# A change to a kernel

A Trainium2 kernel in raw Bass for eight cores. Each change is traced through the code before it is run; then its result is given, and at the end why.

## The reference

~~~python
import numpy as np
import jax
import jax.numpy as jnp
def _softmax(x, axis=-1):
    return jax.nn.softmax(x, axis=axis)
def _gelu(x):
    return jax.nn.gelu(x, approximate=True)
def _silu(x):
    return jax.nn.silu(x)
def _sigmoid(x):
    return jax.nn.sigmoid(x)
def _layernorm(x, axis=-1, eps=1e-5):
    m = jnp.mean(x, axis=axis, keepdims=True)
    v = jnp.var(x, axis=axis, keepdims=True)
    return (x - m) / jnp.sqrt(v + eps)
def _scatter_add(tgt, idx, src, axis=0):
    return tgt.at[idx].add(src)
def _segment_sum(src, seg, n):
    return jax.ops.segment_sum(src, seg, n)
kernel_name = 'mk_prb_d1_jaxref_2048_fada21'
def setup_inputs(seed: int = 0):
    np.random.seed(seed)
    _w = jnp.asarray
    def _L0_attn_setup():
        import jax, jax.numpy as jnp
        import numpy as np
        H = 2048
        I = 4096
        N = 128
        HEADS = 64
        P = 64
        K = 4
        CHUNK = 256
        DT_MIN, DT_MAX = (0.0, 100.0)
        EPS = 1e-05
        def segsum(x):
            T = x.shape[-1]
            cs = jnp.cumsum(x, axis=-1)
            d = cs[..., :, None] - cs[..., None, :]
            mask = jnp.tril(jnp.ones((T, T), dtype=bool))
            return jnp.where(mask, d, -jnp.inf)
        key = jax.random.key(seed)
        ks = jax.random.split(key, 8)
        return {'hidden_states': jax.random.normal(ks[0], (2, 4096, H), jnp.float32), 'in_proj_w': jax.random.normal(ks[1], (2 * (I + N) + HEADS, H), jnp.float32) * 0.02, 'conv_w': jax.random.normal(ks[2], (I + 2 * N, 1, K), jnp.float32) * 0.2, 'conv_b': jax.random.normal(ks[3], (I + 2 * N,), jnp.float32) * 0.02, 'dt_bias': jax.random.uniform(ks[4], (HEADS,), jnp.float32), 'A_log': jnp.log(jax.random.uniform(ks[5], (HEADS,), jnp.float32, 1.0, 16.0)), 'D': jnp.ones((HEADS,), jnp.float32), 'norm_w': jnp.ones((I,), jnp.float32), 'out_proj_w': jax.random.normal(ks[6], (H, I), jnp.float32) * 0.02}
    _L0_attn_in = _L0_attn_setup()
    def _L0_ffn_setup():
        import jax, jax.numpy as jnp
        import numpy as np
        D = 2048
        H_TOTAL = 8192
        E = 8
        K = 2
        HE = H_TOTAL // E
        B, S = (2, 2048)
        key = jax.random.key(seed)
        ks = jax.random.split(key, 8)
        scale_up = 1.0 / np.sqrt(D)
        scale_dn = 1.0 / np.sqrt(HE)
        return {'x': jax.random.normal(ks[0], (B, S, D), dtype=jnp.float32), 'Wg1': jax.random.normal(ks[1], (E, D), dtype=jnp.float32) * 0.02, 'Wg2': jax.random.normal(ks[2], (E, E), dtype=jnp.float32) * 0.2, 'Wup': jax.random.uniform(ks[3], (E, HE, D), dtype=jnp.float32, minval=-scale_up, maxval=scale_up), 'bup': jax.random.uniform(ks[4], (E, HE), dtype=jnp.float32, minval=-scale_up, maxval=scale_up), 'Wdown': jax.random.uniform(ks[5], (E, D, HE), dtype=jnp.float32, minval=-scale_dn, maxval=scale_dn), 'bdown': jax.random.uniform(ks[6], (E, D), dtype=jnp.float32, minval=-scale_dn, maxval=scale_dn)}
    _L0_ffn_in = _L0_ffn_setup()
    _d = {
        "L0_attn_hidden_states": _L0_attn_in["hidden_states"],
        "L0_attn_in_proj_w": _L0_attn_in["in_proj_w"],
        "L0_attn_conv_w": _L0_attn_in["conv_w"],
        "L0_attn_conv_b": _L0_attn_in["conv_b"],
        "L0_attn_dt_bias": _L0_attn_in["dt_bias"],
        "L0_attn_A_log": _L0_attn_in["A_log"],
        "L0_attn_D": _L0_attn_in["D"],
        "L0_attn_norm_w": _L0_attn_in["norm_w"],
        "L0_attn_out_proj_w": _L0_attn_in["out_proj_w"],
        "L0_ffn_Wg1": _L0_ffn_in["Wg1"],
        "L0_ffn_Wg2": _L0_ffn_in["Wg2"],
        "L0_ffn_Wup": _L0_ffn_in["Wup"],
        "L0_ffn_bup": _L0_ffn_in["bup"],
        "L0_ffn_Wdown": _L0_ffn_in["Wdown"],
        "L0_ffn_bdown": _L0_ffn_in["bdown"],
    }
    _x0 = _d["L0_attn_hidden_states"]
    _d["L0_attn_hidden_states"] = jax.random.normal(jax.random.fold_in(jax.random.key(seed), 1), (8, 2048, 2048), dtype=_x0.dtype)
    del _x0
    return _d
def reference(L0_attn_hidden_states, L0_attn_in_proj_w, L0_attn_conv_w, L0_attn_conv_b, L0_attn_dt_bias, L0_attn_A_log, L0_attn_D, L0_attn_norm_w, L0_attn_out_proj_w, L0_ffn_Wg1, L0_ffn_Wg2, L0_ffn_Wup, L0_ffn_bup, L0_ffn_Wdown, L0_ffn_bdown):
    def _L0_attn_ref(hidden_states, in_proj_w, conv_w, conv_b, dt_bias, A_log, D, norm_w, out_proj_w):
        import jax, jax.numpy as jnp
        import numpy as np
        H = 2048
        I = 4096
        N = 128
        HEADS = 64
        P = 64
        K = 4
        CHUNK = 256
        DT_MIN, DT_MAX = (0.0, 100.0)
        EPS = 1e-05
        def segsum(x):
            T = x.shape[-1]
            cs = jnp.cumsum(x, axis=-1)
            d = cs[..., :, None] - cs[..., None, :]
            mask = jnp.tril(jnp.ones((T, T), dtype=bool))
            return jnp.where(mask, d, -jnp.inf)
        b, l, _ = hidden_states.shape
        zxbcdt = hidden_states @ in_proj_w.T
        z, xBC, dt = jnp.split(zxbcdt, [I, I + (I + 2 * N)], axis=-1)
        conv = jax.lax.conv_general_dilated(xBC.transpose(0, 2, 1), conv_w, (1,), [(K - 1, 0)], dimension_numbers=('NCH', 'OIH', 'NCH'), feature_group_count=I + 2 * N)
        xBC = jax.nn.silu((conv + conv_b[None, :, None]).transpose(0, 2, 1))
        x, B, C = jnp.split(xBC, [I, I + N], axis=-1)
        A = -jnp.exp(A_log)
        dt = jnp.clip(jax.nn.softplus(dt + dt_bias), DT_MIN, DT_MAX)
        X = x.reshape(b, l, HEADS, P) * dt[..., None]
        Adt = dt * A
        c = l // CHUNK
        Xc = X.reshape(b, c, CHUNK, HEADS, P)
        Bc = B.reshape(b, c, CHUNK, N)
        Cc = C.reshape(b, c, CHUNK, N)
        Ac = Adt.reshape(b, c, CHUNK, HEADS).transpose(0, 3, 1, 2)
        A_cum = jnp.cumsum(Ac, axis=-1)
        L = jnp.exp(segsum(Ac))
        Y_diag = jnp.einsum('bcln,bcsn,bhcls,bcshp->bclhp', Cc, Bc, L, Xc)
        decay_states = jnp.exp(A_cum[..., -1:] - A_cum)
        states = jnp.einsum('bcln,bhcl,bclhp->bchpn', Bc, decay_states, Xc)
        states = jnp.concatenate([jnp.zeros_like(states[:, :1]), states], axis=1)
        chunk_A = jnp.pad(A_cum[..., -1], ((0, 0), (0, 0), (1, 0)))
        decay_chunk = jnp.exp(segsum(chunk_A))
        new_states = jnp.einsum('bhzc,bchpn->bzhpn', decay_chunk, states)
        prev_states = new_states[:, :-1]
        Y_off = jnp.einsum('bcln,bchpn,bhcl->bclhp', Cc, prev_states, jnp.exp(A_cum))
        y = (Y_diag + Y_off).reshape(b, l, HEADS, P)
        y = y + x.reshape(b, l, HEADS, P) * D[None, None, :, None]
        y = y.reshape(b, l, I)
        yf = y.astype(jnp.float32)
        yf = yf * jax.lax.rsqrt(jnp.mean(yf * yf, axis=-1, keepdims=True) + EPS)
        yf = yf * jax.nn.silu(z.astype(jnp.float32))
        y = (norm_w * yf).astype(hidden_states.dtype)
        return y @ out_proj_w.T
    def _L0_ffn_ref(x, Wg1, Wg2, Wup, bup, Wdown, bdown):
        import jax, jax.numpy as jnp
        import numpy as np
        D = 2048
        H_TOTAL = 8192
        E = 8
        K = 2
        HE = H_TOTAL // E
        B, S = (2, 2048)
        Bd, Sd, Dd = x.shape
        T = Bd * Sd
        xt = x.reshape(T, Dd)
        logits = jnp.tanh(xt @ Wg1.T) @ Wg2.T
        _, top_idx = jax.lax.top_k(logits, K)
        top_logits = jnp.take_along_axis(logits, top_idx, axis=1)
        top_scores = jax.nn.softmax(top_logits.astype(jnp.float32), axis=1).astype(logits.dtype)
        rows = jnp.arange(T)[:, None]
        scores = jnp.zeros_like(logits).at[rows, top_idx].set(top_scores)
        up = jnp.einsum('td,ehd->teh', xt, Wup) + bup
        h = jax.nn.silu(up)
        down = jnp.einsum('teh,eoh->teo', h, Wdown) + bdown
        out = jnp.einsum('te,teo->to', scores, down)
        return out.reshape(Bd, Sd, Dd)
    x = L0_attn_hidden_states
    xn = _layernorm(x, axis=-1)
    x = x + _L0_attn_ref(xn, L0_attn_in_proj_w, L0_attn_conv_w, L0_attn_conv_b, L0_attn_dt_bias, L0_attn_A_log, L0_attn_D, L0_attn_norm_w, L0_attn_out_proj_w) + _L0_ffn_ref(xn, L0_ffn_Wg1, L0_ffn_Wg2, L0_ffn_Wup, L0_ffn_bup, L0_ffn_Wdown, L0_ffn_bdown)
    return x
~~~

## The kernel

This version passes the check below. Parts that the changes do not touch are left out, as marked.

~~~python
import contextlib
import numpy as np
import concourse.bass as bass
import concourse.mybir as mybir
from concourse.bass_utils import run_bass_kernel_spmd
F32 = mybir.dt.float32
BF16 = mybir.dt.bfloat16
I32 = mybir.dt.int32
AF = mybir.ActivationFunctionType
ALU = mybir.AluOpType
AX = mybir.AxisListType
T = 2048
# ... lines 13 to 19 left out
CH = 128
NCH = T // CH
EXP = 8
HE = 1024
KT = D // 128
NTT = T // 128
HT = T // 2
# ... lines 27 to 30 left out
WROW = KT * HE
NHALF = 68
# ... lines 33 to 38 stand in the diff
        self.at = {name: k + 1 for k, name in enumerate(names)}
    def __call__(self, i, name):
        return i * self.n + self.at[name]
class Kernel:
# ... lines 43 to 45 left out
    def sem(self, name):
        return self.stack.enter_context(self.nc.semaphore(name))
# ... lines 48 to 51 left out
    def sb(self, name, shape, dt, scope=None, side=None):
        st = scope if scope is not None else self.stack
        if side is None:
            return st.enter_context(self.nc.sbuf_tensor(name, list(shape), dt))
        return st.enter_context(self.nc.sbuf_tensor(name, list(shape), dt, side=side))
    def build(self):
        nc = self.nc
        self.x_h = self.din("x", [T, D])
        self.wz_h = self.din("wz", [8, 128, KT * 512])
# ... lines 61 to 79 left out
        self.negHE_h = self.din("negHE", [24, 8 * CH])
        self.one3_h = self.din("one3", [3, CH])
# ... lines 82 to 84 left out
        self.xg_h = self.dint("xg", [32, 2, 128, 8 * 128], BF16)
        self.scoh_h = self.dint("scoh", [128, 128], BF16)
        self.csA_h = self.dint("csA", [NCH, 3, NH, CH], BF16)
        self.csB_h = self.dint("csB", [NCH, NH, 3, CH], BF16)
# ... lines 89 to 92 left out
        self.wob_h = self.dint("wob", [3, 128, 32 * 512], BF16)
        self.ygt_h = self.dint("ygt", [NCH, 128, I4], BF16)
# ... lines 95 to 103 stand in the diff
        self.bup = self.sb("bup16", [16, HE], BF16)
        self.wi = self.sb("wi", [128, NBLK], I32)
# ... lines 106 to 109 left out
        self.pall = self.stack.enter_context(nc.psum_tensor("psumAll", [128, 4096], F32))
        self.pb = [self.pall[:, i * 512:(i + 1) * 512] for i in range(8)]
        self.s_wz = [self.sem(f"wz_loaded{b}") for b in range(2)]
# ... lines 113 to 122 left out
        self.wz = [self.early[:, b * KT * 512:(b + 1) * KT * 512] for b in range(2)]
# ... lines 124 to 134 left out
        self.ya0, self.yb0 = [self.late[:, I4 + b * D:I4 + (b + 1) * D] for b in range(2)]
# ... lines 136 to 150 left out
        self.gg = [carve(256, True) for b in range(2)]
# ... lines 152 to 167 left out
        self.s_x = [self.sem(f"xc_loaded{b}") for b in range(2)]
        self.s_zl = [self.sem(f"z_loaded{b}") for b in range(3)]
        self.s_hd = [self.sem(f"hd_loaded{b}") for b in range(2)]
        self.s_xst = [self.sem(f"x_stored{b}") for b in range(2)]
# ... lines 172 to 181 left out
        fs, c = divmod(k, NCH)
# ... lines 183 to 186 left out
        fs, c = divmod(k, NCH)
# ... lines 188 to 190 left out
        fs, cq = divmod(g, 4)
# ... lines 192 to 196 left out
        fs, c = divmod(k, NCH)
# ... lines 198 to 200 left out
    def gather_rows(self, e, last, t, ya, yb):
        b = t % 2
        for y, sem, c in ((ya, self.s_ya[b], t), (yb, self.s_yb[b], NTT + t)):
            e.indirect_dma_start(y, None, self.ys_h,
                                 bass.IndirectOffsetOnAxis(self.sli[:, c:c + 1], 0),
                                 bounds_check=last, oob_is_err=False).then_inc(sem, 16)
    def load_h(self, e, b):
        e.dma_start(self.hd[b % 2], self.ht_h[b]).then_inc(self.s_hd[b % 2], 16)
    def phase1(self):
# ... lines 210 to 216 left out
        wz, s_wz = self.wz, self.s_wz
# ... lines 218 to 226 left out
        s_x = [self.sem(f"x_loaded{b}") for b in range(3)]
# ... lines 228 to 243 left out
        s_zm = self.sem("za_matmul")
# ... lines 245 to 345 left out
        def scalar(e):
            def lnexp(t):
                e.wait_ge(s_st, t + 1)
                e.activation(lnst[:, t * 8 + 2:t * 8 + 3], lnst[:, t * 8 + 1:t * 8 + 2], AF.Ln,
                             bias=epsc[:, :]).then_inc(s_ln, 1)
                e.wait_ge(s_ln, t + 1)
                e.activation(lnst[:, t * 8 + 3:t * 8 + 4], lnst[:, t * 8 + 2:t * 8 + 3], AF.Exp,
                             scale=-0.5).then_inc(s_rs, 1)
            def apply(t):
# ... lines 355 to 357 left out
                e.activation(xnf[t % 2][:, :], xt[t % 3][:, :], AF.Identity,
                             scale=lnst[:, t * 8 + 3:t * 8 + 4],
                             bias=lnst[:, t * 8 + 4:t * 8 + 5]).then_inc(s_ap, 1)
# ... lines 361 to 441 left out
    def phase2(self):
        nc, pb, pall = self.nc, self.pb, self.pall
# ... lines 444 to 447 left out
        cacc = [self.sb(f"cacc{b}", [128, HT], F32, st) for b in range(2)]
        xs = [self.sb(f"xs{b}", [128, HT], BF16, st) for b in range(2)]
        xgst = [self.sb(f"xgst{b}", [128, HT], BF16, st) for b in range(2)]
# ... lines 451 to 490 left out
        s_set = self.sem("p2_set")
# ... lines 492 to 498 left out
        s_xst = self.s_xst
        s_r = self.sem("route_dve")
        s_ra = self.sem("route_act")
# ... lines 502 to 570 left out
        users = [job for n in range(NHALF) for job in mid(n) + post(n) if job[0] != "u"]
# ... lines 572 to 585 left out
        def set_user_before(n):
            for m in range(n - 1, -1, -1):
                if conv_set(m) == conv_set(n):
                    return m
# ... lines 590 to 595 stand in the diff
        def sync(e):
            e.dma_start(convw[:, :], self.convw_h).then_inc(s_k, 16)
# ... lines 598 to 610 left out
            for n in range(NHALF):
                j, hf = divmod(n, 2)
# ... lines 613 to 619 stand in the diff
                    e.dma_start(self.scoh_h, scoT).then_inc(s_sco, 16)
                if n == 16:
                    e.wait_ge(s_ra, ra(0, "ds"))
# ... lines 623 to 633 left out
                if n == PRE:
# ... lines 635 to 645 left out
                    for b in range(2):
                        e.wait_ge(s_xst[b], 16 * 4)
# ... lines 648 to 712 left out
        def tensor(e):
# ... lines 714 to 804 left out
            for n in range(NHALF):
                j, hf = divmod(n, 2)
# ... lines 807 to 827 left out
        def scalar(e):
            def tap3(n):
# ... lines 830 to 833 left out
                e.activation(cacc[n % 2][:, :], half_psum(n), AF.Copy,
                             scale=convw[:, j * 4 + 3:j * 4 + 4]).then_inc(s_ct, 1)
            def silu(n):
# ... lines 837 to 840 left out
                dst = self.bct[:, n * HT:(n + 1) * HT] if n < 4 else xs[n % 2][:, :]
                e.activation(dst, cacc[n % 2][:, :], AF.Silu, bias=convb[:, j:j + 1]
                             ).then_inc(s_xs, 1)
            def evict(n):
                i = tr_index(n)
                e.wait_ge(s_tr, i + 1)
                if n < 2:
# ... lines 848 to 856 stand in the diff
                dst = self.csA_h if name[0] == "A" else self.csB_h
                nb_ = int(name[1])
                for c2 in range(2):
                    for i3 in range(3):
                        src = spl[b][c2 * 64:(c2 + 1) * 64, i3 * 512:(i3 + 1) * 512].rearrange(
                            "h (r l) -> h r l", r=4)
                        rows = dst[8 * nb_ + c2:8 * nb_ + 8:2]
# ... lines 864 to 888 left out
            e.activation(l1, l1p, AF.Tanh).then_inc(s_ra, 1)
            e.wait_ge(s_k, 128)
            for n in range(NHALF):
# ... lines 892 to 898 left out
                if n == 2:
                    e.activation(ab, uu, AF.Abs).then_inc(s_ra, 1)
                    e.wait_ge(s_ra, ra(0, "abs"))
                    e.activation(ab, ab, AF.Exp, scale=-1.0).then_inc(s_ra, 1)
                    e.wait_ge(s_ra, ra(0, "exp"))
                    e.wait_ge(s_set, 4)
                    e.activation(ab, ab, AF.Ln, bias=self.onec).then_inc(s_ra, 1)
                    e.activation(eA, alog, AF.Exp).then_inc(s_ra, 1)
                if n == 3:
                    e.wait_ge(s_r, r(0, "dif"))
                    e.activation(th, dif, AF.Tanh, scale=0.5).then_inc(s_ra, 1)
                if n == 10:
                    e.wait_ge(s_r, r(0, "lm"))
                    e.activation(lnd, lnd, AF.Ln).then_inc(s_ra, 1)
                if n == 17:
                    e.wait_ge(s_r, r(0, "dsx"))
                    e.activation(by_group(ea), from_heads(csS), AF.Exp).then_inc(s_ra, 1)
                    e.activation(by_group(gx), from_heads(clS), AF.Exp).then_inc(s_ra, 1)
                    e.activation(dsx, dsx, AF.Exp).then_inc(s_ra, 1)
                for job in post(n):
                    run(job)
# ... lines 920 to 928 stand in the diff
                e.wait_ge(s_r, r(0, name))
            def conv(n):
                j, hf = divmod(n, 2)
                cb, ps, hl = cacc[n % 2], half_psum(n), halo[j % 2]
                e.wait_ge(s_ct, n + 1)
                if hf == 0:
                    e.tensor_copy(hl[:, 0:3], ps[:, HT - 3:HT]).then_inc(s_hl, 1)
                for kk in (2, 1, 0):
# ... lines 937 to 939 left out
                    if hf == 1:
                        e.wait_ge(s_hl, 4 * j + s)
                        e.scalar_tensor_tensor(
                            cb[:, 0:s], hl[:, 3 - s:3], convw[:, j * 4 + kk:j * 4 + kk + 1],
                            cb[:, 0:s], ALU.mult, ALU.add).then_inc(s_hl, 1)
                    if hf == 1 and kk == 0:
                        e.wait_ge(s_hl, 4 * j + 4)
                    e.scalar_tensor_tensor(
                        cb[:, s:HT], ps[:, 0:HT - s], convw[:, j * 4 + kk:j * 4 + kk + 1],
                        cb[:, s:HT], ALU.mult, ALU.add).then_inc(s_cd, 1)
# ... lines 950 to 970 left out
            def top_two():
# ... lines 972 to 978 left out
                e.tensor_tensor(v, ge, cst[:, C_DESC:C_DESC + 128], ALU.mult).then_inc(s_r, 1)
# ... lines 980 to 1069 left out
            def slot_blocks():
                bio = cst[:, C_BIO:C_BIO + NBLK + 1]
                e.tensor_scalar(sdiv, slf, 1.0 / 128, None, ALU.mult).then_inc(s_r, 1)
# ... lines 1073 to 1082 left out
                e.tensor_scalar(vals[:, :, 0:NBLK], oh39, cst[:, C_PIX:C_PIX + 1], None,
                                ALU.mult).then_inc(s_r, 1)
# ... lines 1085 to 1103 left out
            def expert_bias():
# ... lines 1105 to 1110 left out
                e.scalar_tensor_tensor(self.bup[:, :], buph, cst[0:16, C_LOM:C_LOM + 1], bupf,
                                       ALU.mult, ALU.add).then_inc(s_r, 1)
            def step_sizes():
                e.wait_ge(s_ra, ra(0, "eA"))
# ... lines 1115 to 1118 left out
                e.scalar_tensor_tensor(heads(aa), heads(dt), -1.0, bm(eA, NCH),
                                       ALU.mult, ALU.mult).then_inc(s_r, 1)
                e.tensor_scalar(lnd, dt, 1e-37, None, ALU.max).then_inc(s_r, 1)
            e.memset(ones16, 1.0).then_inc(s_set, 1)
# ... lines 1123 to 1128 stand in the diff
            def gate_u(u):
                b, h = divmod(u, 2)
# ... lines 1131 to 1133 left out
                e.scalar_tensor_tensor(h16[b % 2][:, h * 512:(h + 1) * 512], ut[h], 1.0,
                                       pb[5 + h][:, :], ALU.add, ALU.mult).then_inc(s_uh, 1)
            e.wait_ge(s_k, 128)
            logits_in()
            for n in range(NHALF):
# ... lines 1139 to 1168 left out
                if n == 18:
                    e.wait_ge(s_ra, ra(0, "ds"))
# ... lines 1171 to 1183 left out
    def phase3(self):
        nc, pb, pall = self.nc, self.pb, self.pall
        st = contextlib.ExitStack()
        btok = self.btok
        ea, gg, w16, dl, dr, xc = self.ea, self.gg, self.w16, self.dl, self.dr, self.xc
        hd, z16, zt, y, sq = self.hd, self.z16, self.zt, self.y, self.sq
        s_dl, s_dr, s_x, s_zl, s_hd = self.s_dl, self.s_dr, self.s_x, self.s_zl, self.s_hd
        wz = [self.late, self.sb("wzs1", [128, KT * 512], BF16, st)]
        dfx = [self.sb(f"dfx{b}", [128, 512], BF16, st) for b in range(2)]
        P32 = self.sb("P32", [128, 512], F32, st)
        P16 = [self.sb(f"P16_{b}", [128, 512], BF16, st) for b in range(2)]
        Gm = self.sb("Gm", [128, NCH * CH], BF16, st)
        XD = [self.sb(f"XD{b}", [128, 512], BF16, st) for b in range(2)]
        yst = [self.sb(f"yst{b}", [128, 512], BF16, st) for b in range(4)]
        ygs = [self.sb(f"ygs{b}", [128, 512], BF16, st) for b in range(3)]
        Mt = [self.sb(f"Mt{b}", [128, 1024], BF16, st) for b in range(3)]
        Xd = [self.sb(f"Xd{b}", [128, 512], BF16, st) for b in range(2)]
        yg = [self.sb(f"yg{b}", [128, 512], BF16, st) for b in range(2)]
# ... lines 1202 to 1208 stand in the diff
        s_zt = self.sem("z_tanh")
        s_zs = self.sem("z_gated")
        s_yo = self.sem("yoff_matmul")
        s_st = self.sem("state_matmul")
        s_yd = self.sem("ydiag_matmul")
# ... lines 1214 to 1216 left out
        s_df = self.sem("skip_factors")
        s_xD = self.sem("XD_done")
        s_pg = self.sem("state_decayed")
        s_pa = self.sem("state_added")
        s_p16 = self.sem("state_cast")
        s_y = self.sem("y_done")
        s_yg = self.sem("y_gated")
# ... lines 1224 to 1226 left out
        s_ygst = [self.sem(f"ygT_stored{b}") for b in range(3)]
        s_dn = self.sem("down_matmul")
        s_de = self.sem("down_evicted")
        s_ys = [self.sem(f"rows_stored{b}") for b in range(4)]
# ... lines 1231 to 1237 stand in the diff
            if k < NZ0:
                w = NZ0 - D0
                return range(DQ * (k - D0) // w, DQ * (k - D0 + 1) // w)
            w = D1 - NZ0
            return range(DQ + (NDU - DQ) * (k - NZ0) // w,
                         DQ + (NDU - DQ) * (k - NZ0 + 1) // w)
# ... lines 1244 to 1246 left out
        def n_state(k):
            return (k // NCH) * (NCH - 1) + k % NCH
# ... lines 1249 to 1252 left out
        def hq(x, k):
            fs, c = divmod(k, NCH)
            return x[fs % 2][:, c * 8:c * 8 + 8].unsqueeze(2).broadcast_to([128, 8, PP])
        def hq4(x, k):
            fs, c = divmod(k, NCH)
            return x[fs % 2][:, c * 8:c * 8 + 8].rearrange("p (j h) -> p j h", j=4).unsqueeze(
                3).broadcast_to([128, 4, 2, PP])
        def bth(x):
# ... lines 1261 to 1267 stand in the diff
            ring += [("d", n) for n in d1 + d2]
            if k >= 1:
                ring.append(("t", k - 1))
        ring.append(("t", NI - 1))
# ... lines 1272 to 1282 left out
        def sync(e):
            def store_y(k):
                fs, c = divmod(k, NCH)
                e.wait_ge(s_ye, 4 * (k + 1))
                e.dma_start(self.ygt_h[c, :, fs * 512:(fs + 1) * 512], ygs[k % 3][:, :]
                            ).then_inc(s_ygst[k % 3], 16)
            def store_rows(n):
                b, u = divmod(n, 4)
                e.wait_ge(s_de, n + 1)
                e.dma_start(self.ys_h[b * 128:(b + 1) * 128, u * 512:(u + 1) * 512],
                            yst[n % 4][:, :]).then_inc(s_ys[n % 4], 16)
            for b in range(2):
                e.wait_ge(self.s_xst[b], 16 * 32)
            for k in range(NI):
                fs, c = divmod(k, NCH)
                if k % 4 == 0 and k + 4 < NI:
                    if k >= 4:
                        e.wait_ge(s_yd, k)
# ... lines 1301 to 1305 left out
                if k + 2 < NZ0:
                    if k >= 1:
                        e.wait_ge(s_yg, k)
# ... lines 1309 to 1315 left out
                if k == D1:
                    store_rows(NDU - 1)
                if k >= 2:
                    store_y(k - 2)
                if k == LATE:
                    e.wait_ge(s_zm, 5 * NCH)
                    for b in range(3):
                        e.wait_ge(s_ygst[b], 16 * len(range(b, 7 * NCH + 1, 3)))
                    e.dma_start(self.ygc0, self.ygt_h[0]).then_inc(self.s_ygc[0], 16)
            store_y(NI - 2)
            store_y(NI - 1)
            for b in range(3):
                e.wait_ge(s_ygst[b], 16 * len(range(b, NI, 3)))
            for b in range(4):
                e.wait_ge(s_ys[b], 16 * (NDU // 4))
        def pool(e):
            row = e.alloc_register("last_expert_row3")
# ... lines 1333 to 1361 stand in the diff
                        e.wait_ge(s_dn, n)
# ... lines 1363 to 1366 left out
                if k % NCH == 0 and 3 <= k // NCH <= 6:
                    fs = k // NCH + 1
                    e.wait_ge(s_zm, NCH * (fs - 3))
                    e.dma_start(wz[fs % 2][:, :], self.wz_h[fs]).then_inc(self.s_wz[fs % 2], 16)
                if 40 <= k < 112 and k % 3 == 0:
                    n = (k - 40) // 3
                    o, q = divmod(n, 8)
# ... lines 1374 to 1389 stand in the diff
                    e.wait_ge(s_gm, c)
                e.matmul(pb[0][:, 0:128], self.bct[:, c * CH:(c + 1) * CH],
                         self.bct[:, T + c * CH:T + (c + 1) * CH],
                         start=True, stop=True).then_inc(s_g, 1)
            def decay(k):
                e.wait_ge(s_dl[k % 4], 16 * (k // 4 + 1))
                e.wait_ge(s_dr[k % 3], 16 * (k // 3 + 1))
                if k >= 1:
                    e.wait_ge(s_ex, k)
# ... lines 1399 to 1401 left out
                m.then_inc(s_dm, 1)
            def zgroup(k):
                fs, c = divmod(k, NCH)
                n = k - NZ0
                e.wait_ge(self.s_wz[fs % 2], 16 * (fs // 2 + 1))
# ... lines 1407 to 1412 left out
                m.then_inc(s_zm, 1)
            def yoff(k):
                c = k % NCH
                i = n_off(k)
                e.wait_ge(s_p16, i + 1)
# ... lines 1418 to 1429 left out
            def ydiag(k):
                e.wait_ge(s_m, k + 1)
                e.wait_ge(s_x[(k // 4) % 2], 16 * (k // 8 + 1))
                e.wait_ge(s_xD, k + 1)
# ... lines 1434 to 1455 left out
            def ygt(k):
                e.wait_ge(s_yg, k + 1)
# ... lines 1458 to 1467 left out
            for k in range(NI):
# ... lines 1469 to 1481 left out
                if NZ0 <= k + 1 < NI:
# ... lines 1483 to 1487 left out
            ygt(NI - 1)
        def scalar(e):
            def tanh_z(k):
                n = k - NZ0
                e.wait_ge(s_zm, n + 1)
                if n >= 2:
                    e.wait_ge(s_zs, n - 1)
                e.activation(zt[n % 2], pb[0][:, :], AF.Tanh, scale=0.5
                             ).then_inc(s_zt, 1)
            def square(k):
# ... lines 1498 to 1500 left out
                    e.wait_ge(s_sq, k)
# ... lines 1502 to 1511 stand in the diff
                if i >= 2:
                    e.wait_ge(s_yo, i - 1)
                e.activation(P16[i % 2][:, :], P32[:, :], AF.Copy).then_inc(s_p16, 1)
            def evict_down(n):
                e.wait_ge(s_dn, n + 1)
                if n >= 4:
                    e.wait_ge(s_ys[n % 4], 16 * (n // 4))
                e.activation(yst[n % 4][:, :], ring_bank(("d", n))[:, :], AF.Copy, scale=0.5
                             ).then_inc(s_de, 1)
            def evict_ygt(k):
# ... lines 1522 to 1528 left out
                for j in range(4):
                    e.activation(ygs[k % 3][:, j * 128:(j + 1) * 128],
                                 pv[:, j * 128:(j + 1) * 128], AF.Copy,
                                 scale=self.nwcol[:, fs * 4 + j:fs * 4 + j + 1]
                                 ).then_inc(s_ye, 1)
            dexp(0)
            for k in range(NI):
                d1, d2 = first_downs(k)
                if k == 1:
                    for b in range(2):
                        e.wait_ge(self.s_xst[b], 16 * 32)
# ... lines 1540 to 1543 left out
                if k + 3 < NI:
# ... lines 1545 to 1555 left out
            evict_ygt(NI - 1)
        def vector(e):
            def skip_factors(fs):
                if fs == 0:
                    e.wait_ge(self.s_dc, 16)
                if fs >= 2:
                    e.wait_ge(s_xD, NCH * (fs - 1))
# ... lines 1563 to 1572 stand in the diff
                                ALU.mult).then_inc(s_gm, 1)
            def mask(k):
                c = k % NCH
                mt = Mt[k % 3][:, :].rearrange("p (h l) -> p h l", h=8)
                e.wait_ge(s_ex, k + 1)
                e.wait_ge(s_gm, min(k, NCH - 1) + 1)
                e.tensor_tensor(mt, mt, Gm[:, c * CH:(c + 1) * CH].unsqueeze(1)
                                .broadcast_to([128, 8, CH]), ALU.mult).then_inc(s_m, 1)
            def xdec(k):
                i = n_state(k)
                e.wait_ge(s_x[(k // 4) % 2], 16 * (k // 8 + 1))
                e.wait_ge(self.s_cst[(k // NCH) % 2], 48 * (k // (2 * NCH) + 1))
                if i >= 2:
                    e.wait_ge(s_st, i - 1)
                e.tensor_tensor(Xd[i % 2][:, :].rearrange("p (j h q) -> p j h q", j=4, h=2),
                                x_item(k).rearrange("p j (h q) -> p j h q", h=2),
                                hq4(w16, k), ALU.mult).then_inc(s_xd, 1)
            def gate_z(k):
                n = k - NZ0
                e.wait_ge(s_zt, n + 1)
                e.wait_ge(s_yg, k - 2)
                e.scalar_tensor_tensor(z16[k % 3], zt[n % 2], 1.0, pb[0][:, :],
                                       ALU.add, ALU.mult).then_inc(s_zs, 1)
            def scale_off(k):
                i = n_off(k)
                e.wait_ge(s_yo, i + 1)
                if k >= 2:
                    e.wait_ge(s_sq, k - 1)
# ... lines 1601 to 1609 stand in the diff
                                    ).then_inc(s_pa, 1)
                else:
                    if i >= 1:
                        e.wait_ge(s_p16, i)
                    e.tensor_copy(P32[:, :], pb[4][:, :]).then_inc(s_pa, 1)
            def add_y(k):
                yb = y[k % 2]
                e.wait_ge(s_yd, k + 1)
# ... lines 1618 to 1620 left out
                else:
                    if k >= 2:
                        e.wait_ge(s_sq, k - 1)
                        e.wait_ge(s_yg, k - 1)
                    e.tensor_copy(yb, pb[5][:, :]).then_inc(s_y, 1)
            def gate_y(k):
# ... lines 1627 to 1630 left out
                    e.wait_ge(s_zl[k % 3], 16 * (k // 3 + 1))
                if k >= 2:
# ... lines 1633 to 1652 stand in the diff
                    gram_mask(k + 1)
                if c < NCH - 1:
                    add_state(k)
                if k + 1 < NI and (k + 1) % NCH < NCH - 1:
                    xdec(k + 1)
                add_y(k)
# ... lines 1659 to 1664 stand in the diff
            block.tensor(tensor)
            block.vector(vector)
# ... lines 1667 to 1670 left out
    def phase4(self):
# ... lines 1672 to 1674 left out
        ygc = [self.ygc0, self.sb("ygc1", [128, I4], BF16, st)[:, :], self.bct[:, :]]
        acc = [self.sb(f"acc{b}", [128, D], F32, st) for b in range(3)]
        ya = [self.ya0, self.sb("ya1", [128, D], BF16, st)[:, :]]
        yb = [self.yb0, self.sb("yb1", [128, D], BF16, st)[:, :]]
# ... lines 1679 to 1684 left out
        s_ra = self.sem("rms_act")
        s_yg, s_ya, s_yb = self.s_ygc, self.s_ya, self.s_yb
        s_x = [self.sem(f"xres_loaded{b}") for b in range(3)]
# ... lines 1688 to 1690 left out
        s_om = self.sem("out_matmul")
# ... lines 1692 to 1700 left out
        def sync(e):
            def load(t):
                e.wait_ge(s_om, place[(t - 3, 3)] + 1)
                e.dma_start(ygc[t % 3], self.ygt_h[t]).then_inc(s_yg[t % 3], 16)
# ... lines 1705 to 1715 stand in the diff
            for t in range(NTT):
                e.wait_ge(s_of, place[(t, 3)] + 1)
# ... lines 1718 to 1723 left out
        def pool(e):
# ... lines 1725 to 1727 left out
            def rows(t):
                if t >= 2:
                    e.wait_ge(s_ad, 2 * (t - 1))
                self.gather_rows(e, last, t, ya[t % 2], yb[t % 2])
# ... lines 1732 to 1745 stand in the diff
                ab = acc[t % 3]
                e.wait_ge(s_x[t % 3], 16 * (t // 3 + 1))
# ... lines 1748 to 1754 left out
                e.scalar_tensor_tensor(ab[:, :], ya[b], self.wts[:, t:t + 1], ab[:, :],
                                       ALU.mult, ALU.add).then_inc(s_ad, 1)
                e.wait_ge(s_yb[b], 16 * (t // 2 + 1))
                e.wait_ge(s_ad, 2 * t + 1)
                e.scalar_tensor_tensor(ab[:, :], yb[b], self.wts[:, NTT + t:NTT + t + 1],
                                       ab[:, :], ALU.mult, ALU.add).then_inc(s_ad, 1)
            def final(n):
                t, s = order[n]
                sl = slice(s * 512, (s + 1) * 512)
                e.wait_ge(s_om, n + 1)
                e.wait_ge(s_ad, 2 * t + 2)
                e.scalar_tensor_tensor(acc[t % 3][:, sl], pb[n % 4][:, :], rst[:, t:t + 1],
                                       acc[t % 3][:, sl], ALU.mult, ALU.add).then_inc(s_of, 1)
            e.tensor_reduce(rst[:, :], self.ss[:, :].rearrange("p (c q) -> p c q", q=8), AX.X,
# ... lines 1769 to 1778 stand in the diff
                final(n)
                final(n + 1)
                if t + 1 < NTT:
                    prep(t + 1)
                final(n + 2)
                final(n + 3)
        def tensor(e):
            def bias(t):
                for s in range(4):
                    if t >= 1:
                        e.wait_ge(s_be, 4 * (t - 1) + s + 1)
                    e.matmul(pb[4 + s][:, :], scoT[:, t * 128:(t + 1) * 128],
                             bdn16[:, s * 512:(s + 1) * 512], start=True, stop=True
                             ).then_inc(s_bm, 1)
            for n, (t, s) in enumerate(order):
                if t >= 2 and s == (3 if t == 2 else 1) and t + 1 < NTT:
                    bias(t + 1)
                e.wait_ge(s_yg[t % 3], 16 * (t // 3 + 1))
# ... lines 1797 to 1800 left out
                for j in range(32):
                    m = e.matmul(pb[n % 4][:, :], ygc[t % 3][:, j * 128:(j + 1) * 128],
# ... lines 1803 to 1813 stand in the diff
            block.scalar(scalar)
# ... lines 1815 to 1817 left out
def shared_weights(inputs):
# ... lines 1819 to 1823 left out
    w["wz"] = asc(win[:, :I4].reshape(KT, 128, 8, 512).transpose(2, 1, 0, 3)
# ... lines 1825 to 1886 left out
~~~

## The check

Each version is built for the chip and then run in the instruction-level simulator with its race detector on. The run must end, and the outputs must be finite and agree with the reference within bounds. A version can fail by a data race, a semaphore race, a deadlock, NaN or inf, wrong values, a read of memory that it has not written, or a refusal by the build. The simulator fills memory that was never written with NaN and refuses most reads of bytes that still belong to an earlier tile.

## Change 1, to the kernel above

~~~diff
--- before.py
+++ after.py
@@ -33,6 +33,7 @@
 FAR = 1e6
 C_DESC, C_KEEP, C_THR, C_EP1, C_BIO, C_ONE = 0, 128, 256, 272, 280, 320
 C_T16, C_PIX, C_CL1, C_LOM, C_IOM, C_N = 328, 344, 345, 346, 347, 475
+EXP_BOUND = 4.7
 class Count:
     def __init__(self, *names):
         self.n = len(names)
@@ -95,9 +96,10 @@
         self.idf = self.sb("idf_s", [128, 128], F32)
         self.id16 = self.sb("id16", [128, 128], BF16)
         self.tril = self.sb("tril_s", [128, 128], F32)
-        self.cconst = self.sb("cconst", [128, 2], F32)
+        self.cconst = self.sb("cconst", [128, 3], F32)
         self.epsc = self.cconst[:, 0:1]
         self.onec = self.cconst[:, 1:2]
+        self.boundc = self.cconst[:, 2:3]
         self.sli = self.sb("sli", [128, 32], I32)
         self.wts = self.sb("wts", [128, 32], F32)
         self.eqT = self.sb("eqT", [16, NBLK], BF16)
@@ -590,6 +592,10 @@
             return None
         def conv_bank(n, b2):
             return (0, 2, 5)[conv_set(n)] + b2
+        def x_out(x):
+            if x == 63:
+                return cacc[0][:, :].bitcast(BF16)[:, 0:1024]
+            return xgst[x % 2][:, :]
         def half_psum(n):
             c0 = conv_bank(n, 0) * 512
             return pall[:, c0:c0 + 1024]
@@ -613,7 +619,7 @@
                 if n >= 4:
                     i = n - 4
                     e.wait_ge(s_te, tr_index(n) + 1)
-                    e.dma_start(self.xg_h[j - 2, hf], xgst[i % 2][:, :]
+                    e.dma_start(self.xg_h[j - 2, hf], x_out(i)
                                 ).then_inc(s_xst[i % 2], 16)
                 if n == 3:
                     e.wait_ge(s_r, r(0, "scoT"))
@@ -848,9 +854,9 @@
                     dst = self.btok[:, n * HT:(n + 1) * HT]
                 else:
                     x = n - 4
-                    if x >= 2:
+                    if 2 <= x < 63:
                         e.wait_ge(s_xst[x % 2], 16 * (x // 2))
-                    dst = xgst[x % 2][:, :]
+                    dst = x_out(x)
                 e.activation(dst, pb[4][:, :].bitcast(BF16), AF.Copy).then_inc(s_te, 1)
             def store_split(name, b):
                 e.wait_ge(s_r, r(0, f"{name}s3"))
@@ -920,9 +926,10 @@
                 for i, name in enumerate(("A0", "A1", "B0", "B1")):
                     if n == small_at[name] + 2:
                         store_split(name, i)
+            evict(NHALF - 3)
+            evict(NHALF - 2)
             silu(NHALF - 1)
-            for n in range(NHALF - 3, NHALF):
-                evict(n)
+            evict(NHALF - 1)
         def vector(e):
             smv = self.smallS[:, :].rearrange("p (t c) -> p t c", t=NTT)
             def w(name):
@@ -1123,6 +1130,7 @@
             e.memset(onesf[:, :], 1.0).then_inc(s_set, 1)
             e.memset(self.epsc, EPS_RMS).then_inc(s_set, 1)
             e.memset(self.onec, 1.0).then_inc(s_set, 1)
+            e.memset(self.boundc, EXP_BOUND).then_inc(s_set, 1)
             def copy_sum(name, dst):
                 e.wait_ge(s_rp, rp(0, name))
                 e.tensor_copy(dst, pb[7][:, :]).then_inc(s_r, 1)
@@ -1202,7 +1210,7 @@
         s_g = self.sem("g_matmul")
         s_gm = self.sem("g_masked")
         s_dm = self.sem("decay_matmul")
-        s_cl = self.sem("decay_clamped")
+        s_cl = self.sem("decay_bounded")
         s_ex = self.sem("decay_exp")
         s_m = self.sem("decay_masked")
         s_zm = self.sem("z_matmul")
@@ -1231,7 +1239,7 @@
         NI = 8 * NCH
         NDU = 4 * NBLK
         NZ0 = 2 * NCH
-        D0, D1, DQ = 4, 112, 45
+        D0, D1, DQ = 4, 121, 45
         def downs(k):
             if k < D0 or k >= D1:
                 return range(0)
@@ -1261,7 +1269,7 @@
             return x.rearrange("p (h q) -> p h q", h=8)
         def x_item(k):
             return xc[(k // 4) % 2].rearrange("p (j t c) -> p j t c", j=4, t=4)[:, :, k % 4, :]
-        LATE = 7 * NCH + 5
+        LATE, LATE_ROWS = 7 * NCH + 5, 7 * NCH + 12
         ring = []
         for k in range(NI):
             d1, d2 = first_downs(k)
@@ -1333,29 +1341,12 @@
             e.reg_mov(row, EXP * 128 - 1)
             slot = e.alloc_register("last_slot3")
             e.reg_mov(slot, NBLK * 128 - 1)
-            def skip_x(k):
-                fs = k // NCH
-                e.wait_ge(s_x[(k // 4) % 2], 16 * (k // 8 + 1))
-                e.wait_ge(s_df, fs + 1)
-                if k >= 2:
-                    e.wait_ge(s_yd, k - 1)
-                e.tensor_tensor(XD[k % 2][:, :].rearrange("p (j c) -> p j c", j=4), x_item(k),
-                                dfx[fs % 2][:, :].rearrange("p (j c) -> p j c", j=4), ALU.mult
-                                ).then_inc(s_xD, 1)
-            def decay_state(k):
-                e.wait_ge(s_p16, n_state(k))
-                e.tensor_tensor(bth(P32[:, :]), bth(P32[:, :]), hq(gg, k), ALU.mult
-                                ).then_inc(s_pg, 1)
             for b in range(2):
                 e.wait_ge(self.s_xst[b], 16 * 32)
-            for fs in (2, 3):
-                e.dma_start(wz[fs % 2][:, :], self.wz_h[fs]).then_inc(self.s_wz[fs % 2], 16)
-            skip_x(0)
             for k in range(NI):
-                if 1 <= k % NCH < NCH - 1:
-                    decay_state(k)
-                if k + 1 < NI:
-                    skip_x(k + 1)
+                if k in (6, 16):
+                    fs = 2 if k == 6 else 3
+                    e.dma_start(wz[fs % 2][:, :], self.wz_h[fs]).then_inc(self.s_wz[fs % 2], 16)
                 for n in downs(k):
                     b, u = divmod(n - 1, 4)
                     if n >= 1 and b + 1 < NBLK:
@@ -1374,16 +1365,16 @@
                     cols = slice(q * 2048, (q + 1) * 2048)
                     e.dma_start(self.wob_h[o, :, cols], self.wo_h[1 + o, :, cols]
                                 ).then_inc(self.s_wob[o], 16)
-                if k == LATE:
-                    e.wait_ge(s_zm, 5 * NCH)
-                    for b in range(4):
-                        e.wait_ge(s_ys[b], 16 * (NDU // 4))
-                    self.gather_rows(e, slot, 0, self.ya0, self.yb0)
                 if k == D1:
                     e.wait_ge(s_dn, NDU)
                     for h in range(2):
                         e.dma_start(self.wbuf[h][:, :], self.wo_h[0, :, h * 8192:(h + 1) * 8192]
                                     ).then_inc(self.s_wo[0], 16)
+                if k == LATE_ROWS:
+                    e.wait_ge(s_zm, 5 * NCH)
+                    for b in range(4):
+                        e.wait_ge(s_ys[b], 16 * (NDU // 4))
+                    self.gather_rows(e, slot, 0, self.ya0, self.yb0)
         def tensor(e):
             def gram(c):
                 if c >= 1:
@@ -1502,10 +1493,14 @@
                 e.activation(sq, y[k % 2], AF.Square,
                              accum_out=self.ss[:, c * 8 + fs:c * 8 + fs + 1]).then_inc(s_sq, 1)
             def dexp(k):
-                e.wait_ge(s_cl, k + 1)
+                e.wait_ge(s_dm, k + 1)
                 if k >= 3:
                     e.wait_ge(s_yd, k - 2)
-                e.activation(Mt[k % 3][:, :], pall[:, 512:1536], AF.Exp).then_inc(s_ex, 1)
+                e.activation(pall[:, 512:1536], pall[:, 512:1536], AF.Relu, scale=-1.0,
+                             bias=self.boundc).then_inc(s_cl, 1)
+                e.wait_ge(s_cl, k + 1)
+                e.activation(Mt[k % 3][:, :], pall[:, 512:1536], AF.Exp, scale=-1.0,
+                             bias=self.boundc).then_inc(s_ex, 1)
             def cast(k):
                 i = n_state(k)
                 e.wait_ge(s_pa, i + 1)
@@ -1563,10 +1558,15 @@
                 e.tensor_copy(bth(dfx[fs % 2][:, :]),
                               self.dcol[:, fs * 8:fs * 8 + 8].unsqueeze(2).broadcast_to(
                                   [128, 8, PP])).then_inc(s_df, 1)
-            def clamp(k):
-                e.wait_ge(s_dm, k + 1)
-                e.tensor_scalar(pall[:, 512:1536], pall[:, 512:1536], 4.7, None, ALU.min
-                                ).then_inc(s_cl, 1)
+            def skip_x(k):
+                fs = k // NCH
+                e.wait_ge(s_x[(k // 4) % 2], 16 * (k // 8 + 1))
+                e.wait_ge(s_df, fs + 1)
+                if k >= 2:
+                    e.wait_ge(s_yd, k - 1)
+                e.tensor_tensor(XD[k % 2][:, :].rearrange("p (j c) -> p j c", j=4), x_item(k),
+                                dfx[fs % 2][:, :].rearrange("p (j c) -> p j c", j=4), ALU.mult
+                                ).then_inc(s_xD, 1)
             def gram_mask(c):
                 e.wait_ge(s_g, c + 1)
                 e.tensor_tensor(Gm[:, c * CH:(c + 1) * CH], pb[0][:, 0:128], self.tril[:, :],
@@ -1601,9 +1601,15 @@
                     e.wait_ge(s_yg, k - 1)
                 e.tensor_tensor(bth(y[k % 2]), bth(pb[3][:, :]), hq(ea, k), ALU.mult
                                 ).then_inc(s_e1, 1)
+            def decay_state(k):
+                e.wait_ge(s_p16, n_state(k))
+                e.tensor_tensor(bth(P32[:, :]), bth(P32[:, :]), hq(gg, k), ALU.mult
+                                ).then_inc(s_pg, 1)
             def add_state(k):
                 i = n_state(k)
                 e.wait_ge(s_st, i + 1)
+                if k == 0:
+                    e.wait_ge(self.s_xst[1], 16 * 32)
                 if k % NCH >= 1:
                     e.wait_ge(s_pg, n_decay(k) + 1)
                     e.tensor_tensor(P32[:, :], P32[:, :], pb[4][:, :], ALU.add
@@ -1633,20 +1639,20 @@
                     e.wait_ge(s_yt, k - 1)
                 e.tensor_tensor(yg[k % 2][:, :], y[k % 2], z16[k % 3], ALU.mult
                                 ).then_inc(s_yg, 1)
-            clamp(0)
             gram_mask(0)
             xdec(0)
             skip_factors(0)
+            skip_x(0)
             mask(0)
             e.wait_ge(self.s_nw, 16)
             e.tensor_scalar(self.nwcol[:, 8:32], self.nwcol[:, 8:32], 0.5, None, ALU.mult
                             ).then_inc(s_nwh, 1)
             for k in range(NI):
                 c = k % NCH
-                if k + 1 < NI:
-                    clamp(k + 1)
                 if k >= NZ0:
                     gate_z(k)
+                if 1 <= c < NCH - 1:
+                    decay_state(k)
                 if c >= 1:
                     scale_off(k)
                 if k + 1 < NCH:
@@ -1659,6 +1665,8 @@
                 gate_y(k)
                 if c == NCH - 2 and k + 2 < NI:
                     skip_factors(k // NCH + 1)
+                if k + 1 < NI:
+                    skip_x(k + 1)
                 if k + 1 < NI:
                     mask(k + 1)
         with nc.Block() as block:
@@ -1705,11 +1713,11 @@
                 e.wait_ge(s_ost[t % 3], 16 * (t // 3))
                 e.dma_start(acc[t % 3][:, :], self.x_h[t * 128:(t + 1) * 128, :]
                             ).then_inc(s_x[t % 3], 16)
-            e.dma_start(ygc[1], self.ygt_h[1]).then_inc(s_yg[1], 16)
             e.dma_start(scoT.rearrange("e (t c) -> e t c", t=NTT),
                         self.scoh_h.rearrange("(t e) c -> e t c", t=NTT)).then_inc(s_sc, 16)
+            e.dma_start(ygc[1], self.ygt_h[1]).then_inc(s_yg[1], 16)
+            e.dma_start(ygc[2], self.ygt_h[2]).then_inc(s_yg[2], 16)
             e.dma_start(acc[0][:, :], self.x_h[0:128, :]).then_inc(s_x[0], 16)
-            e.dma_start(ygc[2], self.ygt_h[2]).then_inc(s_yg[2], 16)
             for t in range(1, 3):
                 e.dma_start(acc[t][:, :], self.x_h[t * 128:(t + 1) * 128, :]
                             ).then_inc(s_x[t], 16)
@@ -1732,14 +1740,19 @@
             for t in range(1, NTT):
                 rows(t)
         def scalar(e):
-            for o in range(3):
+            def load_wo(o):
                 e.wait_ge(self.s_wob[o], 16 * 8)
                 e.dma_start(wo[1 + o][:, :], self.wob_h[o]).then_inc(self.s_wo[1 + o], 16)
+            load_wo(0)
             e.wait_ge(s_rs, 1)
             e.activation(rst[:, :], rst[:, :], AF.Ln, scale=1.0 / I4, bias=self.epsc
                          ).then_inc(s_ra, 1)
             e.wait_ge(s_ra, 1)
             e.activation(rst[:, :], rst[:, :], AF.Exp, scale=-0.5).then_inc(s_ra, 1)
+            e.wait_ge(s_om, 1)
+            load_wo(1)
+            e.wait_ge(s_om, 4)
+            load_wo(2)
         def vector(e):
             def prep(t):
                 b = t % 2
@@ -1769,10 +1782,11 @@
                             ALU.add).then_inc(s_rs, 1)
             for t in range(3):
                 prep(t)
-            e.wait_ge(s_ra, 2)
-            for s in range(4):
-                for t in range(3):
-                    final(3 * s + t)
+                if t == 0:
+                    e.wait_ge(s_ra, 2)
+                final(t)
+            for n in range(3, 12):
+                final(n)
             prep(3)
             for t in range(3, NTT):
                 n = place[(t, 0)]
@@ -1803,11 +1817,11 @@
                                  wo_block(s, j),
                                  start=(j == 0), stop=(j == 31))
                 m.then_inc(s_om, 1)
-                if n < 3:
-                    if n == 0:
+                if 1 <= n < 4:
+                    if n == 1:
                         e.wait_ge(s_sc, 16)
                         e.wait_ge(s_bd, 16)
-                    bias(n)
+                    bias(n - 1)
         with nc.Block() as block:
             block.tensor(tensor)
             block.vector(vector)
~~~

### Trace

1. The hunks, in order.
 - `EXP_BOUND`; `cconst` goes from 2 to 3 columns; new `boundc`.
 - `x_out(63)` sends the last x tile to the first 1024 bf16 of `cacc[0]`; the store uses it. `evict` drops its `s_xst` wait for x=63.
 - Tail: `evict(65)`, `evict(66)`, `silu(67)`, `evict(67)`.
 - A fifth memset on `s_set`.
 - `D1` 112→121; `LATE_ROWS` = 124.
 - Pool loses `skip_x` and `decay_state`; wz loads for fs=2,3 move to k=6,16; `gather_rows` moves to k=124.
 - `dexp`: Relu in place on PSUM banks 1-2, then Exp. `clamp` is removed.
 - Vector gains `skip_x`, `decay_state` and a wait on `s_xst[1]`.
 - Phase 4: sync loads reordered, `load_wo` spread out, first finals interleaved with prep, `bias` one step later.

2. `boundc`. Vector writes it with a memset in phase 2, after the four earlier memsets, so the printed `e.wait_ge(s_set, 4)` still means the same four. Scalar reads it in phase 3, a later block, after phase-2 scalar waits on later vector work such as `s_r` and the convolution results. All 128 partitions are written. It is an fp32 `[128,1]` bias, a legal pointer operand. Growth is 4 bytes.

3. `x_out(63)`. `cacc[0]` is 1024 fp32 = 2048 bf16 per partition, so 1024 fit. Does anything still use `cacc[0]`? Its last user is n=66: conv(66) on vector, then silu(66) on scalar. evict(67) waits for the transpose of n=67, which follows silu(67), itself behind silu(66). No n=68 exists. The store goes to `xg_h[31,1]`, in bounds. Ordered.

4. Semaphore `s_xst[1]`. The stores of x=61 and x=63 can now be in flight together. Does any wait want an intermediate value? x=61 waits for 16·30 before its own store is issued; x=63 no longer waits; phase 3 waits for 16·32, the full total. The Trainium skill's DMA page warns that two DMAs sharing a semaphore can satisfy a smaller threshold early; only the total is awaited, so that hazard does not arise.

5. `cacc[0]` is scoped to phase 2 and its bytes return in phase 3 while the DMA may still read them. Sync and pool wait for both `s_xst` at their start, scalar at k=1. Vector writes Gm, Xd, dfx, `Mt[0]` and now `XD[0]` (formerly behind pool's wait) before any such wait, and P32 behind the new `self.s_xst[1], 16 * 32`. Phase-3 offsets are wz 0-16 KiB, dfx 16-18, P32 18-20, P16 20-22, Gm 22-26, XD 26-28. With `cacc[0]` at s, xgst lies at s+12 to s+16. If s is about 18, the DMA source falls on P32, just what the new wait guards, and XD meets only cacc[1] or xs, which no store reads. s depends on lines 444-447, left out; a clash with XD needs s between 10 and 16 or 24 and 28. Not shown, so a residual risk.

6. Tail order. evict(65) and evict(66) need transposes 65 and 66, which need silu up to 66 only. silu(67) needs conv(67), whose `tap3` was issued within the loop. Transpose 67 follows evict(66) through `s_te`. Nothing waits backwards, on the printed lines.

7. `dexp`. Relu(4.7−x) then exp(4.7−r) equals exp(min(x,4.7)). For x=−1e6, r is about 1e6 and exp gives 0; for large x, r=0 and exp(4.7) is finite, then masked by Gm. The Relu writes fp32 into PSUM, legal for ScalarE. `s_cl` k+1 stands between the two activations; `decay(k)` waits `s_ex` ≥ k before rewriting banks 1-2; `s_dm` k+1 precedes the Relu. No engine overlaps on these banks.

8. `skip_x` on vector. skip_x(0) follows skip_factors(0) and waits `s_df` 1. At k=15, skip_x(16) needs `s_df` ≥ 2, given by skip_factors(1) at k=14. XD[k%2] reuse: skip_x(k+1) waits `s_yd` ≥ k, already implied by add_y(k). skip_factors(2) at k=30 waits `s_xD` ≥ 16, and 31 are issued by then. Last: skip_x(127) at k=126. `ydiag` gets `s_xD` before vector's add_y asks for its result.

9. `decay_state(k)`, 1≤c≤14, sits before scale_off(k). Can it stall vector in a cycle? It waits for cast(k−1); scale_off(k) waits for yoff(k), which also waits for cast(k−1). So no new dependency enters. P32 was last written by add_state(k−1) and read by that cast, both covered. `gg` was ready by xdec's `s_cst` wait on the same engine.

10. Downs. NZ0=32, w=89; 111 units spread over k=32..120 and the range ends at NDU. All users call `downs`/`first_downs`. Pool at k=121 waits `s_dn` NDU before overwriting wbuf; sync at k=121 issues the last `store_rows`. Gather at k=124 waits for `s_zm` 80 and all `s_ys`; had it stayed at 117 pool would wait there for the last stores ahead of a weight load that the last downs need, so the move is needed. Sync's LATE step at 117 waits only for z groups and y stores.

11. wz loads. fs=2 at pool k=6 goes to `late`, needed by the tensor at k=31; fs=3 at k=16, needed at k=47. Each comes before the k=48 reload, which waits `s_zm` 16. Pool's earlier waits are `s_xst` at its start and downs, independent of z groups.

12. Phase 4. bias(0) follows matmul n=1; prep(0) then final(0) (needs `s_om` 1, `s_ra` 2). bias(1) after n=2 needs prep(0); bias(2) after n=3 needs prep(1), which follows final(0). n=3 needs wo[1], loaded by `load_wo(0)` first. n=4 reuses bank 0 after final(0). load_wo(1) after `s_om` 1 serves n=6; load_wo(2) after `s_om` 4 serves n=9. The finals still run 0..11 in order, so `s_of` counts hold. No cycle.

13. Forecast: each moved instruction keeps its waits. The riskiest new access is the store from `cacc[0]` outliving phase 2; the line expected to close it is `e.wait_ge(self.s_xst[1], 16 * 32)` in `add_state`. The unseen offset leaves a data race as the main alternative.

Verdict before the run: it passes the check (chance of passing: 77 in 100).

### Result

The version passed the check. It also gave the right result on a Trainium2 chip.

## Why change 1 passed

A near version produced NaN or inf:

~~~text
NonfiniteError: dt.float32@psumAll_set+512:[[4096, 128], [1, 1024]]_acted has 55468 nonfinite elements, 42.3187255859375%
~~~

From that version to this one (the hunks that bear on the fault; 6 others are left out):

~~~diff
--- before.py
+++ after.py
@@ -1494,5 +1497,9 @@
                 if k >= 3:
                     e.wait_ge(s_yd, k - 2)
-                e.activation(Mt[k % 3][:, :], pall[:, 512:1536], AF.Exp).then_inc(s_ex, 1)
+                e.activation(pall[:, 512:1536], pall[:, 512:1536], AF.Relu, scale=-1.0,
+                             bias=self.boundc).then_inc(s_cl, 1)
+                e.wait_ge(s_cl, k + 1)
+                e.activation(Mt[k % 3][:, :], pall[:, 512:1536], AF.Exp, scale=-1.0,
+                             bias=self.boundc).then_inc(s_ex, 1)
             def cast(k):
                 i = n_state(k)
@@ -1570,7 +1577,6 @@
                 e.wait_ge(s_ex, k + 1)
                 e.wait_ge(s_gm, min(k, NCH - 1) + 1)
-                e.scalar_tensor_tensor(mt, mt, DT_BOUND, Gm[:, c * CH:(c + 1) * CH].unsqueeze(1)
-                                       .broadcast_to([128, 8, CH]), ALU.min, ALU.mult
-                                       ).then_inc(s_m, 1)
+                e.tensor_tensor(mt, mt, Gm[:, c * CH:(c + 1) * CH].unsqueeze(1)
+                                .broadcast_to([128, 8, CH]), ALU.mult).then_inc(s_m, 1)
             def xdec(k):
                 i = n_state(k)
~~~

The decay exponents reach `pall[:, 512:1536]` unbounded above: entries outside the causal triangle can be large and positive. The riskiest step is therefore `dexp`, which now owns the bound that `clamp` used to apply. Its two lines keep it right: `AF.Relu, scale=-1.0, bias=self.boundc` forms max(4.7−x, 0), and `AF.Exp, scale=-1.0, bias=self.boundc` turns that into exp(min(x, 4.7)), at most about 110. `e.wait_ge(s_cl, k + 1)` orders the in-place PSUM write before its read. The bias column is filled by `e.memset(self.boundc, EXP_BOUND)` in phase 2.

The near version ran `AF.Exp` on the same banks with no bound and applied `DT_BOUND` afterwards, in `mask`. Its message names `psumAll_set+512` over 1024 columns, `_acted`: the result of the activation on banks 1 and 2, 42.3% nonfinite. The infinity arises in the Exp itself, so a later `ALU.min` on `Mt` comes after the check has already failed. The deciding rule is from the code and the message: an exponent must be bounded before Exp, not after.

The near version's run stopped on the nonfinite values, so it shows nothing about `e.wait_ge(self.s_xst[1], 16 * 32)` in `add_state`.

The trace in hindsight. The forecast was right. Step 7 decided it: Relu then Exp equals exp(min(x, 4.7)), finite at both ends, with the `s_cl` wait between. The near version confirms that this bound was the exposed place, though step 13 ranked the `cacc[0]` store above it.

Step 5 rested on a guess: the scope offset of `cacc[0]` depends on left-out lines, and its KiB map was assumed. The pass settles that no race was reported in the simulator on that store; it does not show that the added wait is necessary, since no run removes it alone. Step 10 rested partly on left-out users of `downs`, and step 6 on the left-out `tap3` lines.

To carry over. When a bound before an exponential is moved or replaced, check that it still acts on the exponent before Exp, since a minimum on the result comes after the infinity has been produced.
